# A change to a kernel

A Trainium2 kernel in raw Bass. Each change is traced through the code before it is run; then its result is given, and at the end why.

## The inputs

From the reference program:

~~~python
kernel_name = 'mk_audio_tower_d1_tok_aud1d1024_r4_da87fd'
~~~

The reference program's inputs, by name, type and shape:

~~~text
x: float32 [32, 1024]
L0_tok_W_h: float32 [512, 32]
L0_tok_b_h: float32 [512]
L0_tok_W_o: float32 [256, 512]
L0_tok_b_o: float32 [256]
L0_tok_W_r: float32 [256, 32]
L0_tok_b_r: float32 [256]
L0_attn_Wq: float32 [16, 16]
L0_attn_Wk: float32 [16, 16]
L0_attn_Wv: float32 [16, 16]
L0_attn_W_out: float32 [256, 256]
L0_attn_b_out: float32 [256]
L0_ffn_w_freq_real: float32 [256, 256]
L0_ffn_w_freq_imag: float32 [256, 256]
L0_ffn_bias: float32 [256]
~~~

## The kernel

This version passes the check below. Parts that the changes do not touch are left out, as marked.

~~~python
from contextlib import ExitStack
import concourse.bass as bass
import numpy as np
from concourse import mybir
F32 = mybir.dt.float32
BF16 = mybir.dt.bfloat16
ALU = mybir.AluOpType
ACT = mybir.ActivationFunctionType
AX_X = mybir.AxisListType.X
P = 128
BATCH, LENGTH = 32, 1024
PATCH = 16
TOK = LENGTH // PATCH
TERMS = 6
BIAS = TERMS * PATCH
HID = 512
NC = HID // P
D = 256
HEADS, HD = 16, 16
T = BATCH * TOK // P
GROUP = 4
HALF = D // P
QUADS = 4
EPS = 1e-5
# ... lines 25 to 27 left out
    cosine = np.cos(2 * np.pi * k * n / D)
    sine = np.sin(2 * np.pi * k * n / D)
    sine[0] = np.cos(np.pi * n[0])
# ... lines 31 to 40 left out
FOLDED = np.concatenate([np.arange(P), [P], np.arange(D - 1, P, -1)])
def audio_tower_kernel(nc, a, out):
    with ExitStack() as ctx:
        def sb(name, shape, dtype=F32):
            return ctx.enter_context(nc.sbuf_tensor(name, shape, dtype))
        def sem(name):
            return ctx.enter_context(nc.semaphore(name))
        ident = sb("ident", [P, P])
        ident16 = sb("ident16", [P, P], BF16)
        blocks = sb("blocks", [P, P])
        parity = sb("parity_sb", [P, 4])
        cosine = sb("cosine_sb", [P, D])
        sine = sb("sine_sb", [P, D])
        bh = sb("bh", [P, NC])
        br = sb("br", [P, HALF])
        bo = sb("bo", [P, HALF])
        wf_raw = sb("wf_raw", [P, NC + HALF, 2 * PATCH])
        wb = sb("wb", [P, NC + HALF, PATCH + 1])
        wb_part = [sb(f"wb_part{i}", [P, NC + HALF, PATCH + 1], BF16) for i in range(3)]
        wb_rest = [sb(f"wb_rest{i}", [P, NC + HALF, PATCH + 1]) for i in range(2)]
        w_terms = sb("w_terms", [P, NC + HALF, P], BF16)
        w_termsT = sb("w_termsT", [P, (NC + HALF) * P], BF16)
        wr_termsT = sb("wr_termsT", [P, D], BF16)
        wo_raw = sb("wo_raw", [P, HALF, HID])
        wout_raw = sb("wout_raw", [P, HALF, D])
        woT = sb("woT", [P, NC, D])
        woutT = sb("woutT", [P, HALF, D])
        wqk = sb("wqk", [HD, 3, HD])
        wrep = sb("wrep", [HD, 3, P])
        erep = sb("erep", [HD, P])
        score_w = sb("score_w", [P, P])
        wv_blocks = sb("wv_blocks", [P, P])
# ... lines 73 to 76 left out
        cols = sb("cols", [P, 4, P])
        halfway = sb("halfway", [P, 2, D])
        mix_w = sb("mix_w", [P, HALF, D])
        bout_bc = sb("bout_bc", [P, D])
        fbias_bc = sb("fbias_bc", [P, D])
        xs = sb("xs", [P, T, PATCH])
        x_part = [sb(f"x_part{i}", [P, T, PATCH], BF16) for i in range(3)]
        x_rest = [sb(f"x_rest{i}", [P, T, PATCH]) for i in range(2)]
        x_terms = sb("x_terms", [P, T, P], BF16)
        x_termsT = sb("x_termsT", [P, T * P], BF16)
        hidT = sb("hidT", [P, 2, HID])
        h_all = sb("h_all", [P, T, D])
        hb_all = sb("hb_all", [P, T, D])
        stats1 = sb("stats1", [P, T, 6])
        mv1 = sb("mv1", [P, T, 2])
        ve1 = sb("ve1", [P, T])
        rstd1 = sb("rstd1", [P, T])
        shift1 = sb("shift1", [P, T])
        half_neg = sb("half_neg", [P, T])
        xh = [sb(f"xh{i}", [P, D]) for i in range(2)]
        xblk = [sb(f"xblk{i}", [P, 2, D]) for i in range(2)]
        xT = sb("xT", [P, D])
        xzT = sb("xzT", [P, 2 * HALF, 2, TOK])
        qT = sb("qT", [P, HALF, P])
        rowmax = sb("rowmax", [P, QUADS, 4])
        probs = sb("probs", [P, QUADS, D])
# ... lines 103 to 117 left out
        bank = [ctx.enter_context(nc.psum_tensor(f"bank{i}", [P, 512], F32)) for i in range(8)]
        bank16 = [b[:].bitcast(BF16) for b in bank]
        HID_BANK, MIX_BANK = (0, 1), (5, 6)
        T1_BANK, SIDE_BANK, PROJ_BANK, PV_BANK = 4, 5, 6, 7
        x_loaded, w_loaded, wo_loaded = sem("x_loaded"), sem("w_loaded"), sem("wo_loaded")
        ident_loaded, att_loaded, wout_loaded, freq_loaded, bias_loaded = (
            sem("ident_loaded"), sem("att_loaded"), sem("wout_loaded"), sem("freq_loaded"), sem("bias_loaded"))
        const_set, wb_set, wb_split, x_split = sem("const_set"), sem("wb_set"), sem("wb_split"), sem("x_split")
        w_placed, x_placed = sem("w_placed"), sem("x_placed")
        w_turned, w_copied, x_turned, x_copied = sem("w_turned"), sem("w_copied"), sem("x_turned"), sem("x_copied")
        wo_turned, wo_copied = sem("wo_turned"), sem("wo_copied")
        reps_set, small_done, small_copied = sem("reps_set"), sem("small_done"), sem("small_copied")
        wout_turned, wout_copied, value_done, value_copied = (
            sem("wout_turned"), sem("wout_copied"), sem("value_done"), sem("value_copied"))
        rows_set, cols_set = sem("rows_set"), sem("cols_set")
        halfway_done, halfway_copied, mixw_done, mixw_copied = (
            sem("halfway_done"), sem("halfway_copied"), sem("mixw_done"), sem("mixw_copied"))
        hid_done, silu_done, mix_done = sem("hid_done"), sem("silu_done"), sem("mix_done")
        h_copied, hb_done, stats1_done, mv1_done, ve1_done, rstd1_done, shift1_done = (
# ... lines 137 to 150 left out
        x_tok = a["x"].rearrange("b (n f) -> (b n) f", f=PATCH).rearrange("(t p) f -> p t f", p=P)
        out_tok = out.rearrange("b n d -> (b n) d").rearrange("(t p) d -> p t d", p=P)
        def tile_of(tensor, t):
            return tensor[:, bass.ds(t, 1), :].rearrange("p o n -> p (o n)")
        def first(t, n):
            return isinstance(t, int) and t < n
        def at(i, n):
            return isinstance(i, int) and i == n
        def has(t):
            return not isinstance(t, int) or 0 <= t < T
        X_PARTS = ((0, 0, 3), (1, 3, 2), (2, 5, 1))
        W_PARTS = (0, 1, 2, 0, 1, 0)
        block = ctx.enter_context(nc.Block())
        @block.sync
        def _(sp):
            for g in range(2):
                tiles = slice(g * T // 2, (g + 1) * T // 2)
                sp.dma_start(xs[:, tiles, :], x_tok[:, tiles, :]).then_inc(x_loaded, 16)
            sp.dma_start(wo_raw[:], a["W_o"].rearrange("(c p) i -> p c i", p=P)).then_inc(wo_loaded, 16)
            for i, name in enumerate(("Wq", "Wk", "Wv")):
                sp.dma_start(wqk[:, i, :], a[name]).then_inc(att_loaded, 16)
            sp.dma_start(blocks[:], a["head_blocks"]).then_inc(att_loaded, 16)
            sp.dma_start(parity[:], a["parity"]).then_inc(att_loaded, 16)
            for name, dst in (("wr", fr), ("wi", fi)):
                sp.dma_start(dst[:], a[name].rearrange("(c p) n -> p c n", p=P)).then_inc(freq_loaded, 16)
            def store(t, par):
                sp.wait_ge(y_set, t + 1)
                sp.dma_start(tile_of(out_tok, t), y[par][:]).then_inc(y_stored[par], 16)
            with sp.Fori(0, T // 2) as u:
                store(2 * u, 0)
                store(2 * u + 1, 1)
            for par in range(2):
                sp.wait_ge(y_stored[par], 16 * (T // 2))
        @block.scalar
        def _(act):
            act.dma_start(wf_raw[:, 0:NC, :], a["W_h"].rearrange("(p c) f -> p c f", p=P)).then_inc(w_loaded, 16)
            act.dma_start(wf_raw[:, NC:, :], a["W_r"].rearrange("(p c) f -> p c f", p=P)).then_inc(w_loaded, 16)
            act.dma_start(bh[:], a["b_h"].rearrange("(p c) -> p c", p=P)).then_inc(w_loaded, 16)
            act.dma_start(br[:], a["b_r"].rearrange("(p c) -> p c", p=P)).then_inc(w_loaded, 16)
            act.dma_start(bo[:], a["b_o"].rearrange("(p c) -> p c", p=P)).then_inc(w_loaded, 16)
            act.dma_start(ident[:], a["identity"]).then_inc(ident_loaded, 16)
            act.dma_start(bout_bc[:], a["b_out"].partition_broadcast(P)).then_inc(bias_loaded, 16)
            act.dma_start(cosine[:], a["cosine"]).then_inc(freq_loaded, 16)
            act.dma_start(sine[:], a["sine"]).then_inc(freq_loaded, 16)
            act.dma_start(wout_raw[:], a["W_out"].rearrange("(c p) i -> p c i", p=P)).then_inc(wout_loaded, 16)
            act.dma_start(fbias_bc[:], a["bias"].partition_broadcast(P)).then_inc(bias_loaded, 16)
            act.wait_ge(const_set, 3)
            for part, slot, n in X_PARTS:
                act.wait_ge(x_split, 1 + 2 * part)
                nc.scalar.activation(
                    x_terms[:, :, slot * PATCH:(slot + n) * PATCH].rearrange("p t (n f) -> p t n f", n=n),
                    x_part[part][:].unsqueeze(2).to_broadcast([P, T, n, PATCH]), ACT.Copy).then_inc(x_placed, 1)
            for c in range(NC):
                act.wait_ge(wo_turned, c + 1)
                nc.scalar.activation(woT[:, c, :], bank[2 + c][:, 0:D], ACT.Copy).then_inc(wo_copied, 1)
            for c in range(HALF):
                act.wait_ge(wout_turned, c + 1)
                nc.scalar.activation(woutT[:, c, :], bank[2 + c][:, 0:D], ACT.Copy).then_inc(wout_copied, 1)
            for g in range(2):
                act.wait_ge(x_turned, g + 1)
                nc.scalar.activation(x_termsT[:, g * 1024:(g + 1) * 1024], bank16[6 + g], ACT.Copy).then_inc(x_copied, 1)
            def silu(t, par):
                act.wait_ge(hid_done, t + 1)
                if not first(t, 2):
                    act.wait_ge(mix_done, t - 1)
                nc.scalar.activation(hidT[:, par, :], bank[HID_BANK[par]][:], ACT.Silu).then_inc(silu_done, 1)
            def copy_h(t, par):
                act.wait_ge(mix_done, t + 1)
                nc.scalar.activation(tile_of(h_all, t), bank[MIX_BANK[par]][:, 0:D], ACT.Copy).then_inc(h_copied, 1)
            silu(0, 0)
            silu(1, 1)
            for c in range(HALF):
                act.wait_ge(value_done, c + 1)
                nc.scalar.activation(value_w[:, c, :], bank[2 + c][:, D:2 * D], ACT.Copy).then_inc(value_copied, 1)
            copy_h(0, 0)
            silu(2, 0)
            copy_h(1, 1)
            with act.Fori(1, T // 2 - 1) as u:
                silu(2 * u + 1, 1)
                copy_h(2 * u, 0)
                silu(2 * u + 2, 0)
                copy_h(2 * u + 1, 1)
            def normalize(t, par):
                act.wait_ge(shift1_done, (t // (T // 2) + 1) if isinstance(t, int) else 2)
                if not first(t, 2):
                    act.wait_ge(xblk_same, t - 1)
                    act.wait_ge(xblk_crossed, t - 1)
                nc.scalar.activation(xh[par][:], tile_of(h_all, t), ACT.Identity,
                                     bias=shift1[:, bass.ds(t, 1)], scale=rstd1[:, bass.ds(t, 1)]).then_inc(xh_set, 1)
            def spread_inverse(t):
                act.wait_ge(inv_done, t + 1)
                for half in range(HALF):
                    last = nc.scalar.activation(
                        inv_rows[:, half, :, :].rearrange("p (q e) d -> p q e d", e=2),
                        inv_sum[:, :, half, :].unsqueeze(3).to_broadcast([P, QUADS, 2, HD]), ACT.Copy)
                last.then_inc(inv_spread, 1)
            def exponent(t, j):
                act.wait_ge(shifted, QUADS * t + j + 1)
                nc.scalar.activation(probs[:, j, :], probs[:, j, :], ACT.Exp).then_inc(exp_done, 1)
            def copy_side(lo, hi, n):
                act.wait_ge(side_turned, n)
                nc.scalar.activation(sideT[:, lo:hi], bank[SIDE_BANK][:, lo:hi], ACT.Copy).then_inc(side_copied, 1)
            def copy_x(t):
                act.wait_ge(x1_turned, t + 1)
                nc.scalar.activation(xT[:], bank[T1_BANK][:, 0:D], ACT.Copy).then_inc(xT_copied, 1)
                for e in range(2):
                    nc.scalar.activation(xzT[:, :, e, :], bank[T1_BANK][:, 0:D].rearrange("p (g k) -> p g k", k=TOK),
                                         ACT.Copy, scale=parity[:, e:e + 1]).then_inc(xzT_copied, 1)
            def copy_q(t):
                act.wait_ge(q_done, t + 1)
                nc.scalar.activation(qT[:].rearrange("p a t -> p (a t)"), bank[PV_BANK][:, 0:D],
                                     ACT.Copy).then_inc(q_copied, 1)
            def copy_p(t, part):
                act.wait_ge(p_turned, 2 * t + part + 1)
                nc.scalar.activation(pT[:, 4 * part:4 * part + 4, :].rearrange("p a t -> p (a t)"),
                                     bank[(SIDE_BANK, T1_BANK)[part]][:], ACT.Copy).then_inc(p_copied, 1)
            def copy_halfway():
                act.wait_ge(halfway_done, 2)
                nc.scalar.activation(halfway[:].rearrange("p c n -> p (c n)"), bank[PROJ_BANK][:],
                                     ACT.Copy).then_inc(halfway_copied, 1)
            def copy_mix_weights():
                act.wait_ge(mixw_done, HALF)
                nc.scalar.activation(mix_w[:].rearrange("p c n -> p (c n)"), bank[SIDE_BANK][:],
                                     ACT.Copy, scale=1.0 / D).then_inc(mixw_copied, 1)
            def step(i, par):
                if has(i):
                    spread_inverse(i)
                if has(i + 2):
                    normalize(i + 2, par)
                if has(i) or has(i - 1):
                    copy_side(0 if has(i - 1) else D, 2 * D if has(i) else D, i + 1)
                if has(i + 1):
                    exponent(i + 1, 0)
                    exponent(i + 1, 1)
                if has(i + 2):
                    copy_x(i + 2)
                if has(i + 1):
                    exponent(i + 1, 2)
                    exponent(i + 1, 3)
                if at(i, -1):
                    copy_halfway()
                if at(i, 0):
                    copy_mix_weights()
                if has(i + 2):
                    copy_q(i + 2)
                if has(i + 1):
                    copy_p(i + 1, 0)
                    copy_p(i + 1, 1)
# ... lines 299 to 308 left out
                step(2 * u, 0)
                step(2 * u + 1, 1)
            for i in range(T - 2, T + 1):
                step(i, i % 2)
        @block.gpsimd
        def _(pool):
            nc.gpsimd.memset(w_terms[:], 0.0).then_inc(const_set, 1)
            nc.gpsimd.memset(x_terms[:, :, BIAS + 3:P], 0.0).then_inc(const_set, 1)
            nc.gpsimd.memset(x_terms[:, :, BIAS:BIAS + 3], 1.0).then_inc(const_set, 1)
            nc.gpsimd.memset(half_neg[:], -0.5).then_inc(const_set, 1)
            for i in range(2):
                nc.gpsimd.memset(xblk[i][:], 0.0).then_inc(const_set, 1)
            pool.wait_ge(const_set, 6)
            pool.wait_ge(bias_loaded, 32)
            def residual_bias(g):
                tiles = slice(GROUP * g, GROUP * (g + 1))
                pool.wait_ge(h_copied, GROUP * (g + 1))
                nc.gpsimd.tensor_tensor(hb_all[:, tiles, :], h_all[:, tiles, :],
                                        bout_bc[:].unsqueeze(1).to_broadcast([P, GROUP, D]),
                                        ALU.add).then_inc(hb_done, 1)
            def inv_std1(half):
                tiles = slice(T // 2 * half, T // 2 * (half + 1))
                pool.wait_ge(ve1_done, half + 1)
                nc.gpsimd.tensor_tensor(rstd1[:, tiles], ve1[:, tiles], half_neg[:, tiles],
                                        ALU.pow).then_inc(rstd1_done, 1)
# ... lines 334 to 336 left out
            residual_bias(2)
            def halve_sums(t, part):
                quads = slice(2 * part, 2 * part + 2)
                pr = probs[:, quads, :].rearrange("p q (h s k) -> p (q h) s k", s=2, k=TOK // 2)
                nc.gpsimd.tensor_tensor(half_sums[:, quads, :, :].rearrange("p q h k -> p (q h) k"),
                                        pr[:, :, 0, :], pr[:, :, 1, :], ALU.add).then_inc(half_sums_done, 1)
            def place_same(par):
                for b in range(2):
                    last = nc.gpsimd.tensor_scalar(
                        xblk[par][:, b, :].rearrange("p (g e d) -> p g e d", e=2, d=HD)[:, :, b, :],
                        xh[par][:].rearrange("p (g e d) -> p g e d", e=2, d=HD)[:, :, b, :],
                        parity[:, 2 + b:3 + b], 1.0, ALU.mult, ALU.mult)
                last.then_inc(xblk_same, 1)
            def inv_std2(t):
                pool.wait_ge(ve2_done, t + 1)
                if not first(t, 1):
                    pool.wait_ge(xh2_set, t)
                nc.gpsimd.tensor_tensor(rstd2[:], ve2[:], half_neg[:, 0:1], ALU.pow).then_inc(rstd2_done, 1)
            def add_bias(t, par):
                if not first(t, 2):
                    pool.wait_ge(y_set, t - 1)
                nc.gpsimd.tensor_tensor(h2b[par][:], h2[:], fbias_bc[:], ALU.add).then_inc(h2b_done, 1)
            def step(i, par):
                if has(i + 1):
                    pool.wait_ge(exp_done, QUADS * (i + 1) + 2)
                    if not first(i + 1, 1):
                        pool.wait_ge(sums_done, i + 1)
                    halve_sums(i + 1, 0)
                    if has(i + 2):
                        pool.wait_ge(xh_set, i + 3)
                        if has(i):
                            pool.wait_ge(pv_done, i + 1)
                    pool.wait_ge(exp_done, QUADS * (i + 1) + 4)
                    halve_sums(i + 1, 1)
                if has(i + 2):
                    place_same(par)
                if has(i):
                    inv_std2(i)
                    add_bias(i, par)
            pool.wait_ge(xh_set, 1)
            place_same(0)
            step(-1, 1)
# ... lines 379 to 388 left out
        def _(dve):
            dve.wait_ge(w_loaded, 80)
            nc.vector.tensor_copy(wb[:, :, 0:PATCH], wf_raw[:, :, 0:PATCH]).then_inc(wb_set, 1)
            nc.vector.tensor_reduce(wb[:, :, PATCH], wf_raw[:, :, PATCH:], AX_X, ALU.add).then_inc(wb_set, 1)
            nc.vector.tensor_tensor(br[:], br[:], bo[:], ALU.add).then_inc(wb_set, 1)
            dve.wait_ge(wb_set, 3)
            nc.vector.tensor_tensor(wb[:, 0:NC, PATCH], wb[:, 0:NC, PATCH], bh[:], ALU.add).then_inc(wb_set, 1)
            nc.vector.tensor_tensor(wb[:, NC:, PATCH], wb[:, NC:, PATCH], br[:], ALU.add).then_inc(wb_set, 1)
            def split(src, part, rest, done):
                nc.vector.tensor_copy(part[0][:], src[:]).then_inc(done, 1)
                dve.wait_ge(done, 1)
                nc.vector.tensor_tensor(rest[0][:], src[:], part[0][:], ALU.subtract).then_inc(done, 1)
                dve.wait_ge(done, 2)
                nc.vector.tensor_copy(part[1][:], rest[0][:]).then_inc(done, 1)
                dve.wait_ge(done, 3)
                nc.vector.tensor_tensor(rest[1][:], rest[0][:], part[1][:], ALU.subtract).then_inc(done, 1)
                dve.wait_ge(done, 4)
                nc.vector.tensor_copy(part[2][:], rest[1][:]).then_inc(done, 1)
            dve.wait_ge(wb_set, 5)
            split(wb, wb_part, wb_rest, wb_split)
            dve.wait_ge(x_loaded, 32)
            split(xs, x_part, x_rest, x_split)
            dve.wait_ge(wb_split, 5)
            dve.wait_ge(const_set, 1)
            for slot, part in enumerate(W_PARTS):
                nc.vector.tensor_copy(w_terms[:, :, slot * PATCH:(slot + 1) * PATCH], wb_part[part][:, :, 0:PATCH])
            for part in range(3):
                last = nc.vector.tensor_copy(w_terms[:, :, BIAS + part], wb_part[part][:, :, PATCH])
            last.then_inc(w_placed, 1)
            dve.wait_ge(ident_loaded, 16)
            nc.vector.tensor_copy(ident16[:], ident[:]).then_inc(w_placed, 1)
            dve.wait_ge(att_loaded, 80)
            nc.vector.tensor_copy(wrep[:].rearrange("p i (r d) -> p i r d", d=HD),
                                  wqk[:].unsqueeze(2).to_broadcast([HD, 3, P // HD, HD])).then_inc(reps_set, 1)
            nc.vector.tensor_copy(erep[:].rearrange("p (r d) -> p r d", d=HD),
                                  ident[0:HD, 0:HD].unsqueeze(1).to_broadcast([HD, P // HD, HD])).then_inc(reps_set, 1)
            dve.wait_ge(w_turned, 1)
            nc.vector.tensor_copy(w_termsT[:, 0:HID], bank16[0][:, 0:HID]).then_inc(w_copied, 1)
            dve.wait_ge(w_turned, 2)
            nc.vector.tensor_copy(wr_termsT[:].rearrange("f (p c) -> f c p", c=HALF),
                                  bank16[1][:, 0:D].rearrange("f (c p) -> f c p", c=HALF)).then_inc(w_copied, 1)
            dve.wait_ge(small_done, 1)
            nc.vector.scalar_tensor_tensor(score_w[:], bank[0][:, 0:P], float(D) ** -0.5, blocks[:],
                                           ALU.mult, ALU.mult).then_inc(small_copied, 1)
            dve.wait_ge(small_done, 2)
            nc.vector.tensor_tensor(wv_blocks[:], bank[1][:, 0:P], blocks[:], ALU.mult).then_inc(small_copied, 1)
            dve.wait_ge(freq_loaded, 64)
            nc.vector.tensor_tensor(rows[:, 0, :], fr[:, 0, :], fr[:, 1, :], ALU.add).then_inc(rows_set, 1)
            nc.vector.tensor_tensor(rows[:, 1, :], fi[:, 0, :], fi[:, 1, :], ALU.subtract).then_inc(rows_set, 1)
            nc.vector.tensor_tensor(rows[:, 2, :], fi[:, 0, :], fi[:, 1, :], ALU.add).then_inc(rows_set, 1)
            nc.vector.tensor_tensor(rows[:, 3, :], fr[:, 1, :], fr[:, 0, :], ALU.subtract).then_inc(rows_set, 1)
            dve.wait_ge(rows_set, 4)
            nc.vector.tensor_copy(rows[0:1, 0, :], fr[0:1, 0, :]).then_inc(rows_set, 1)
# ... lines 442 to 452 left out
            def statistics(half):
                with dve.Fori(T // 2 * half, T // 2 * (half + 1)) as t:
                    dve.wait_ge(h_copied, t + 1)
                    nc.vector.bn_stats(tile_of(stats1, t), tile_of(h_all, t)).then_inc(stats1_done, 1)
            def variance1(half):
                tiles = slice(T // 2 * half, T // 2 * (half + 1))
                dve.wait_ge(stats1_done, T // 2 * (half + 1))
                for t in range(T // 2 * half, T // 2 * (half + 1)):
                    nc.vector.bn_aggr(mv1[:, t, :], stats1[:, t, :]).then_inc(mv1_done, 1)
                dve.wait_ge(mv1_done, T // 2 * (half + 1))
                nc.vector.tensor_scalar(ve1[:, tiles], mv1[:, tiles, 1], EPS, None, ALU.add).then_inc(ve1_done, 1)
            def mean_shift(half):
                tiles = slice(T // 2 * half, T // 2 * (half + 1))
                dve.wait_ge(rstd1_done, half + 1)
                nc.vector.scalar_tensor_tensor(shift1[:, tiles], mv1[:, tiles, 0], -1.0, rstd1[:, tiles],
                                               ALU.mult, ALU.mult).then_inc(shift1_done, 1)
            statistics(0)
            variance1(0)
            mean_shift(0)
            statistics(1)
            def place_crossed(t, par):
                dve.wait_ge(xh_set, t + 1)
                for b in range(2):
                    e = 1 - b
                    last = nc.vector.tensor_copy(
                        xblk[par][TOK * e:TOK * e + TOK, b, :].rearrange("p (g e d) -> p g e d", e=2, d=HD)[:, :, e, :],
                        xh[par][TOK * b:TOK * b + TOK, :].rearrange("p (g e d) -> p g e d", e=2, d=HD)[:, :, e, :])
                last.then_inc(xblk_crossed, 1)
            def maximum(t, j):
                dve.wait_ge(scores_done, QUADS * t + j + 1)
                nc.vector.tensor_reduce(rowmax[:, j, :], bank[j][:, 0:D].rearrange("p (h k) -> p h k", k=TOK),
                                        AX_X, ALU.max).then_inc(max_done, 1)
            def shift(t, j):
                dve.wait_ge(max_done, QUADS * t + j + 1)
                nc.vector.tensor_tensor(probs[:, j, :].rearrange("p (h k) -> p h k", k=TOK),
                                        bank[j][:, 0:D].rearrange("p (h k) -> p h k", k=TOK),
                                        rowmax[:, j, :].unsqueeze(2).to_broadcast([P, 4, TOK]),
                                        ALU.subtract).then_inc(shifted, 1)
            def divide(t):
                dve.wait_ge(side_copied, t + 1)
                dve.wait_ge(pv_done, t + 1)
                nc.vector.tensor_tensor(onT[:].rearrange("p a t -> p (a t)"), bank[PV_BANK][:, 0:D],
                                        sideT[:, D:2 * D], ALU.mult).then_inc(on_set, 1)
            def finish(t, par):
                dve.wait_ge(h2b_done, t + 1)
                if not first(t, 2):
                    dve.wait_ge(y_stored[par], 16 * (t // 2) if isinstance(t, int) else (t - par) * 8)
                dve.wait_ge(freq_done, t + 1)
                nc.vector.tensor_tensor(y[par][:], bank[SIDE_BANK][:, 0:D], h2b[par][:], ALU.add).then_inc(y_set, 1)
            def residual(t):
                if not first(t, 1):
                    dve.wait_ge(h2b_done, t)
                dve.wait_ge(proj_done, t + 1)
                nc.vector.tensor_tensor(h2[:], bank[PROJ_BANK][:, 0:D], tile_of(hb_all, t), ALU.add).then_inc(h2_done, 1)
                dve.wait_ge(h2_done, t + 1)
                nc.vector.bn_stats(stats2[:], h2[:]).then_inc(stats2_done, 1)
                dve.wait_ge(stats2_done, t + 1)
            def variance(t):
                nc.vector.bn_aggr(mv2[:], stats2[:]).then_inc(mv2_done, 1)
                dve.wait_ge(mv2_done, t + 1)
                nc.vector.tensor_scalar(ve2[:], mv2[:, 1:2], EPS, None, ALU.add).then_inc(ve2_done, 1)
            def inverse_sums(t):
                dve.wait_ge(half_sums_done, 2 * t + 2)
                nc.vector.tensor_reduce(sums[:].rearrange("p q a e -> p (q a e)"),
                                        half_sums[:].rearrange("p q h k -> p (q h) k"), AX_X,
                                        ALU.add).then_inc(sums_done, 1)
                dve.wait_ge(sums_done, t + 1)
                nc.vector.reciprocal(inv_sum[:], sums[:]).then_inc(inv_done, 1)
            def norm2(t):
                dve.wait_ge(rstd2_done, t + 1)
                nc.vector.tensor_scalar(xh2[:], h2[:], mv2[:, 0:1], rstd2[:, 0:1],
                                        ALU.subtract, ALU.mult).then_inc(xh2_set, 1)
            def step(i, par):
                if has(i - 1):
                    finish(i - 1, 1 - par)
                if has(i):
                    residual(i)
                if has(i + 2):
                    place_crossed(i + 2, par)
                if has(i):
                    variance(i)
                if has(i + 1):
                    inverse_sums(i + 1)
                if has(i):
                    norm2(i)
                if has(i + 2):
                    maximum(i + 2, 0)
                if has(i + 2):
                    maximum(i + 2, 1)
                    shift(i + 2, 0)
                    maximum(i + 2, 2)
                    shift(i + 2, 1)
                    maximum(i + 2, 3)
                if has(i + 1):
                    divide(i + 1)
                if has(i + 2):
                    shift(i + 2, 2)
                    shift(i + 2, 3)
            dve.wait_ge(const_set, 6)
            step(-2, 0)
            variance1(1)
            step(-1, 1)
            mean_shift(1)
            dve.wait_ge(hb_done, T // GROUP)
            for i in range(0, 2):
                step(i, i % 2)
            with dve.Fori(1, T // 2 - 1) as u:
                step(2 * u, 0)
                step(2 * u + 1, 1)
            for i in range(T - 2, T + 1):
                step(i, i % 2)
        @block.tensor
        def _(pe):
            pe.wait_ge(w_placed, 2)
            for c in range(NC):
                last = pe.transpose(bank16[0][:, c * P:(c + 1) * P], w_terms[:, c, :], ident16[:])
            last.then_inc(w_turned, 1)
            for c in range(HALF):
                last = pe.transpose(bank16[1][:, c * P:(c + 1) * P], w_terms[:, NC + c, :], ident16[:])
            last.then_inc(w_turned, 1)
            pe.wait_ge(wo_loaded, 16)
            for c in range(NC):
                for k in range(HALF):
                    last = pe.transpose(bank[2 + c][:, k * P:(k + 1) * P], wo_raw[:, k, bass.ds(c, P, step=NC)],
                                        ident[:])
                last.then_inc(wo_turned, 1)
            pe.wait_ge(x_placed, 3)
            for t in range(T):
                last = pe.transpose(bank16[6 + t // 8][:, t % 8 * P:(t % 8 + 1) * P], x_terms[:, t, :], ident16[:])
                if t % 8 == 7:
                    last.then_inc(x_turned, 1)
            pe.wait_ge(reps_set, 2)
            pe.wait_ge(w_copied, 2)
            pe.matmul(bank[0][:, 0:P], wrep[:, 0, :], wrep[:, 1, :], start=True, stop=True).then_inc(small_done, 1)
            pe.matmul(bank[1][:, 0:P], erep[:], wrep[:, 2, :], start=True, stop=True).then_inc(small_done, 1)
            pe.wait_ge(wout_loaded, 16)
            pe.wait_ge(wo_copied, NC)
            for c in range(HALF):
                for k in range(HALF):
                    last = pe.transpose(bank[2 + c][:, k * P:(k + 1) * P], wout_raw[:, k, c * P:(c + 1) * P], ident[:])
                last.then_inc(wout_turned, 1)
            pe.wait_ge(small_copied, 2)
            pe.wait_ge(x_copied, 2)
            def hidden(t, par):
                if not first(t, 2):
                    pe.wait_ge(silu_done, t - 1)
                for c in range(NC):
                    last = pe.matmul(bank[HID_BANK[par]][:, c * P:(c + 1) * P], w_termsT[:, c * P:(c + 1) * P],
                                     x_termsT[:, bass.ds(t * P, P)], start=True, stop=True)
                last.then_inc(hid_done, 1)
            def mix(t, par):
                pe.wait_ge(silu_done, t + 1)
                if not first(t, 2):
                    pe.wait_ge(h_copied, t - 1)
                for c in range(NC):
                    pe.matmul(bank[MIX_BANK[par]][:, 0:D], hidT[:, par, c * P:(c + 1) * P], woT[:, c, :],
                              start=(c == 0), stop=False)
                pe.matmul(bank[MIX_BANK[par]][:, 0:D], x_termsT[:, bass.ds(t * P, P)], wr_termsT[:],
                          start=False, stop=True).then_inc(mix_done, 1)
            hidden(0, 0)
            hidden(1, 1)
            pe.wait_ge(wout_copied, HALF)
            for c in range(HALF):
                pe.matmul(bank[2 + c][:, D:2 * D], wv_blocks[:], woutT[:, c, :], start=True, stop=True).then_inc(value_done, 1)
            mix(0, 0)
            hidden(2, 0)
            mix(1, 1)
            with pe.Fori(1, T // 2 - 1) as u:
                hidden(2 * u + 1, 1)
                mix(2 * u, 0)
                hidden(2 * u + 2, 0)
                mix(2 * u + 1, 1)
            def scores(t):
                for j in range(QUADS):
# ... lines 627 to 662 left out
            def mix_freq(t):
                pe.wait_ge(side_copied, t + 2)
                for half in range(HALF):
                    last = pe.matmul(bank[SIDE_BANK][:, 0:D], sideT[:, half * P:(half + 1) * P], mix_w[:, half, :],
                                     start=(half == 0), stop=(half == HALF - 1))
                last.then_inc(freq_done, 1)
# ... lines 669 to 676 left out
            def turn_x(t, par):
# ... lines 678 to 683 left out
                last.then_inc(x1_turned, 1)
            def turn_p(t, part):
                pe.wait_ge(exp_done, QUADS * t + 2 * part + 2)
                if part == 0 and at(t, 1):
                    pe.wait_ge(mixw_copied, 1)
# ... lines 689 to 705 left out
            def rows_spectrum():
                pe.wait_ge(cols_set, 4)
                for c in range(2):
                    pe.matmul(bank[PROJ_BANK][:, c * D:(c + 1) * D], cols[:, 2 * c, :], cosine[:], start=True, stop=False)
                    pe.matmul(bank[PROJ_BANK][:, c * D:(c + 1) * D], cols[:, 2 * c + 1, :], sine[:], start=False,
                              stop=True).then_inc(halfway_done, 1)
            def cols_spectrum():
                pe.wait_ge(halfway_copied, 1)
                pe.wait_ge(side_copied, 1)
                for c in range(HALF):
                    pe.matmul(bank[SIDE_BANK][:, c * D:(c + 1) * D], halfway[:, 0, c * P:(c + 1) * P], cosine[:],
                              start=True, stop=False)
                    pe.matmul(bank[SIDE_BANK][:, c * D:(c + 1) * D], halfway[:, 1, c * P:(c + 1) * P], sine[:],
                              start=False, stop=True).then_inc(mixw_done, 1)
            def step(i, par):
                if has(i + 1):
                    pe.wait_ge(xzT_copied, 2 * (i + 2))
                    pe.wait_ge(q_copied, i + 2)
                    scores(i + 1)
                if has(i) or has(i - 1):
                    side(i)
                if has(i):
                    weigh(i, par)
                if has(i + 2):
                    turn_x(i + 2, par)
                if at(i, -1):
                    rows_spectrum()
                if at(i, 0):
                    cols_spectrum()
                if has(i - 1):
                    mix_freq(i - 1)
                if has(i):
                    project(i)
                if has(i + 2):
                    query(i + 2)
                if has(i + 1):
                    turn_p(i + 1, 0)
                    turn_p(i + 1, 1)
# ... lines 744 to 758 left out
_INS = {
# ... lines 760 to 764 left out
def kernel(**inputs):
# ... lines 766 to 773 left out
    for short, v in data.items():
        v = np.ascontiguousarray(v)
        arrays[f"in_{short}"] = v
        args[short] = nc.dram_tensor(f"in_{short}", v.shape, mybir.dt.from_np(v.dtype), kind="ExternalInput").ap()
    out = nc.dram_tensor("out_0", (BATCH, TOK, D), F32, kind="ExternalOutput").ap()
# ... lines 779 to 782 left out
~~~

## The check

Each version is built for the chip and then run in the instruction-level simulator with its race detector on. The run must end, and the outputs must be finite and agree with the reference within bounds. A version can fail by a data race, a semaphore race, a deadlock, NaN or inf, wrong values, a read of memory that it has not written, or a refusal by the build. The simulator fills memory that was never written with NaN and refuses most reads of bytes that still belong to an earlier tile.

## Change 1, to the kernel above

~~~diff
--- before.py
+++ after.py
@@ -12,7 +12,8 @@
 PATCH = 16
 TOK = LENGTH // PATCH
 TERMS = 6
-BIAS = TERMS * PATCH
+TERM = PATCH + 1
+STACK = TERMS * TERM
 HID = 512
 NC = HID // P
 D = 256
@@ -55,9 +56,8 @@
         br = sb("br", [P, HALF])
         bo = sb("bo", [P, HALF])
         wf_raw = sb("wf_raw", [P, NC + HALF, 2 * PATCH])
-        wb = sb("wb", [P, NC + HALF, PATCH + 1])
-        wb_part = [sb(f"wb_part{i}", [P, NC + HALF, PATCH + 1], BF16) for i in range(3)]
-        wb_rest = [sb(f"wb_rest{i}", [P, NC + HALF, PATCH + 1]) for i in range(2)]
+        wb = sb("wb", [P, NC + HALF, TERM])
+        wb_rest = [sb(f"wb_rest{i}", [P, NC + HALF, TERM]) for i in range(2)]
         w_terms = sb("w_terms", [P, NC + HALF, P], BF16)
         w_termsT = sb("w_termsT", [P, (NC + HALF) * P], BF16)
         wr_termsT = sb("wr_termsT", [P, D], BF16)
@@ -80,7 +80,6 @@
         bout_bc = sb("bout_bc", [P, D])
         fbias_bc = sb("fbias_bc", [P, D])
         xs = sb("xs", [P, T, PATCH])
-        x_part = [sb(f"x_part{i}", [P, T, PATCH], BF16) for i in range(3)]
         x_rest = [sb(f"x_rest{i}", [P, T, PATCH]) for i in range(2)]
         x_terms = sb("x_terms", [P, T, P], BF16)
         x_termsT = sb("x_termsT", [P, T * P], BF16)
@@ -93,6 +92,7 @@
         rstd1 = sb("rstd1", [P, T])
         shift1 = sb("shift1", [P, T])
         half_neg = sb("half_neg", [P, T])
+        warm = sb("warm", [P, 1])
         xh = [sb(f"xh{i}", [P, D]) for i in range(2)]
         xblk = [sb(f"xblk{i}", [P, 2, D]) for i in range(2)]
         xT = sb("xT", [P, D])
@@ -122,8 +122,10 @@
         x_loaded, w_loaded, wo_loaded = sem("x_loaded"), sem("w_loaded"), sem("wo_loaded")
         ident_loaded, att_loaded, wout_loaded, freq_loaded, bias_loaded = (
             sem("ident_loaded"), sem("att_loaded"), sem("wout_loaded"), sem("freq_loaded"), sem("bias_loaded"))
-        const_set, wb_set, wb_split, x_split = sem("const_set"), sem("wb_set"), sem("wb_split"), sem("x_split")
-        w_placed, x_placed = sem("w_placed"), sem("x_placed")
+        const_set, wb_set, ident16_set = sem("const_set"), sem("wb_set"), sem("ident16_set")
+        w_placed, w_rest_set, x_placed, x_rest_set = (
+            sem("w_placed"), sem("w_rest_set"), sem("x_placed"), sem("x_rest_set"))
+        x_late_copied = sem("x_late_copied")
         w_turned, w_copied, x_turned, x_copied = sem("w_turned"), sem("w_copied"), sem("x_turned"), sem("x_copied")
         wo_turned, wo_copied = sem("wo_turned"), sem("wo_copied")
         reps_set, small_done, small_copied = sem("reps_set"), sem("small_done"), sem("small_copied")
@@ -158,21 +160,27 @@
             return isinstance(i, int) and i == n
         def has(t):
             return not isinstance(t, int) or 0 <= t < T
-        X_PARTS = ((0, 0, 3), (1, 3, 2), (2, 5, 1))
-        W_PARTS = (0, 1, 2, 0, 1, 0)
+        X_SLOTS = (slice(0, 3), slice(3, 5), slice(5, 6))
+        W_SLOTS = (slice(1, 6, 2), slice(2, 5, 2), slice(0, 1))
+        x_slots = x_terms[:, :, 0:STACK].rearrange("p t (n f) -> p t n f", f=TERM)
+        w_slots = w_terms[:, :, 0:STACK].rearrange("p c (n f) -> p c n f", f=TERM)
         block = ctx.enter_context(nc.Block())
         @block.sync
         def _(sp):
-            for g in range(2):
-                tiles = slice(g * T // 2, (g + 1) * T // 2)
-                sp.dma_start(xs[:, tiles, :], x_tok[:, tiles, :]).then_inc(x_loaded, 16)
+            sp.dma_start(xs[:], x_tok).then_inc(x_loaded, 16)
+            sp.dma_start(ident[:], a["identity"]).then_inc(ident_loaded, 16)
             sp.dma_start(wo_raw[:], a["W_o"].rearrange("(c p) i -> p c i", p=P)).then_inc(wo_loaded, 16)
             for i, name in enumerate(("Wq", "Wk", "Wv")):
                 sp.dma_start(wqk[:, i, :], a[name]).then_inc(att_loaded, 16)
             sp.dma_start(blocks[:], a["head_blocks"]).then_inc(att_loaded, 16)
             sp.dma_start(parity[:], a["parity"]).then_inc(att_loaded, 16)
+            sp.dma_start(wout_raw[:], a["W_out"].rearrange("(c p) i -> p c i", p=P)).then_inc(wout_loaded, 16)
+            sp.dma_start(bout_bc[:], a["b_out"].partition_broadcast(P)).then_inc(bias_loaded, 16)
             for name, dst in (("wr", fr), ("wi", fi)):
                 sp.dma_start(dst[:], a[name].rearrange("(c p) n -> p c n", p=P)).then_inc(freq_loaded, 16)
+            sp.dma_start(cosine[:], a["cosine"]).then_inc(freq_loaded, 16)
+            sp.dma_start(sine[:], a["sine"]).then_inc(freq_loaded, 16)
+            sp.dma_start(fbias_bc[:], a["bias"].partition_broadcast(P)).then_inc(bias_loaded, 16)
             def store(t, par):
                 sp.wait_ge(y_set, t + 1)
                 sp.dma_start(tile_of(out_tok, t), y[par][:]).then_inc(y_stored[par], 16)
@@ -188,27 +196,22 @@
             act.dma_start(bh[:], a["b_h"].rearrange("(p c) -> p c", p=P)).then_inc(w_loaded, 16)
             act.dma_start(br[:], a["b_r"].rearrange("(p c) -> p c", p=P)).then_inc(w_loaded, 16)
             act.dma_start(bo[:], a["b_o"].rearrange("(p c) -> p c", p=P)).then_inc(w_loaded, 16)
-            act.dma_start(ident[:], a["identity"]).then_inc(ident_loaded, 16)
-            act.dma_start(bout_bc[:], a["b_out"].partition_broadcast(P)).then_inc(bias_loaded, 16)
-            act.dma_start(cosine[:], a["cosine"]).then_inc(freq_loaded, 16)
-            act.dma_start(sine[:], a["sine"]).then_inc(freq_loaded, 16)
-            act.dma_start(wout_raw[:], a["W_out"].rearrange("(c p) i -> p c i", p=P)).then_inc(wout_loaded, 16)
-            act.dma_start(fbias_bc[:], a["bias"].partition_broadcast(P)).then_inc(bias_loaded, 16)
-            act.wait_ge(const_set, 3)
-            for part, slot, n in X_PARTS:
-                act.wait_ge(x_split, 1 + 2 * part)
-                nc.scalar.activation(
-                    x_terms[:, :, slot * PATCH:(slot + n) * PATCH].rearrange("p t (n f) -> p t n f", n=n),
-                    x_part[part][:].unsqueeze(2).to_broadcast([P, T, n, PATCH]), ACT.Copy).then_inc(x_placed, 1)
-            for c in range(NC):
+            act.wait_ge(const_set, 1)
+            nc.scalar.activation(warm[:], half_neg[:, 0:1], ACT.Silu)
+            act.wait_ge(x_loaded, 16)
+            for part, src in enumerate((xs, *x_rest)):
+                n = X_SLOTS[part].stop - X_SLOTS[part].start
+                if part > 0:
+                    act.wait_ge(x_rest_set, part)
+                nc.scalar.activation(x_slots[:, :, X_SLOTS[part], 0:PATCH],
+                                     src[:].unsqueeze(2).to_broadcast([P, T, n, PATCH]), ACT.Copy).then_inc(x_placed, 1)
+            for g in range(2):
+                act.wait_ge(x_turned, g + 1)
+                nc.scalar.activation(x_termsT[:, g * HID:(g + 1) * HID], bank16[6 + g][:, 0:HID],
+                                     ACT.Copy).then_inc(x_copied, 1)
+            for c in range(2, NC):
                 act.wait_ge(wo_turned, c + 1)
                 nc.scalar.activation(woT[:, c, :], bank[2 + c][:, 0:D], ACT.Copy).then_inc(wo_copied, 1)
-            for c in range(HALF):
-                act.wait_ge(wout_turned, c + 1)
-                nc.scalar.activation(woutT[:, c, :], bank[2 + c][:, 0:D], ACT.Copy).then_inc(wout_copied, 1)
-            for g in range(2):
-                act.wait_ge(x_turned, g + 1)
-                nc.scalar.activation(x_termsT[:, g * 1024:(g + 1) * 1024], bank16[6 + g], ACT.Copy).then_inc(x_copied, 1)
             def silu(t, par):
                 act.wait_ge(hid_done, t + 1)
                 if not first(t, 2):
@@ -219,10 +222,10 @@
                 nc.scalar.activation(tile_of(h_all, t), bank[MIX_BANK[par]][:, 0:D], ACT.Copy).then_inc(h_copied, 1)
             silu(0, 0)
             silu(1, 1)
+            copy_h(0, 0)
             for c in range(HALF):
                 act.wait_ge(value_done, c + 1)
                 nc.scalar.activation(value_w[:, c, :], bank[2 + c][:, D:2 * D], ACT.Copy).then_inc(value_copied, 1)
-            copy_h(0, 0)
             silu(2, 0)
             copy_h(1, 1)
             with act.Fori(1, T // 2 - 1) as u:
@@ -312,13 +315,16 @@
                 step(i, i % 2)
         @block.gpsimd
         def _(pool):
-            nc.gpsimd.memset(w_terms[:], 0.0).then_inc(const_set, 1)
-            nc.gpsimd.memset(x_terms[:, :, BIAS + 3:P], 0.0).then_inc(const_set, 1)
-            nc.gpsimd.memset(x_terms[:, :, BIAS:BIAS + 3], 1.0).then_inc(const_set, 1)
             nc.gpsimd.memset(half_neg[:], -0.5).then_inc(const_set, 1)
+            nc.gpsimd.memset(w_terms[:, :, STACK:P], 0.0).then_inc(const_set, 1)
+            nc.gpsimd.memset(x_terms[:, :, STACK:P], 0.0).then_inc(const_set, 1)
+            nc.gpsimd.memset(x_slots[:, :, 0:3, PATCH], 1.0).then_inc(const_set, 1)
+            nc.gpsimd.memset(x_slots[:, :, 3:TERMS, PATCH], 0.0).then_inc(const_set, 1)
             for i in range(2):
                 nc.gpsimd.memset(xblk[i][:], 0.0).then_inc(const_set, 1)
-            pool.wait_ge(const_set, 6)
+            pool.wait_ge(ident_loaded, 16)
+            nc.gpsimd.tensor_copy(ident16[:], ident[:]).then_inc(ident16_set, 1)
+            pool.wait_ge(const_set, 7)
             pool.wait_ge(bias_loaded, 32)
             def residual_bias(g):
                 tiles = slice(GROUP * g, GROUP * (g + 1))
@@ -394,29 +400,29 @@
             dve.wait_ge(wb_set, 3)
             nc.vector.tensor_tensor(wb[:, 0:NC, PATCH], wb[:, 0:NC, PATCH], bh[:], ALU.add).then_inc(wb_set, 1)
             nc.vector.tensor_tensor(wb[:, NC:, PATCH], wb[:, NC:, PATCH], br[:], ALU.add).then_inc(wb_set, 1)
-            def split(src, part, rest, done):
-                nc.vector.tensor_copy(part[0][:], src[:]).then_inc(done, 1)
-                dve.wait_ge(done, 1)
-                nc.vector.tensor_tensor(rest[0][:], src[:], part[0][:], ALU.subtract).then_inc(done, 1)
-                dve.wait_ge(done, 2)
-                nc.vector.tensor_copy(part[1][:], rest[0][:]).then_inc(done, 1)
-                dve.wait_ge(done, 3)
-                nc.vector.tensor_tensor(rest[1][:], rest[0][:], part[1][:], ALU.subtract).then_inc(done, 1)
-                dve.wait_ge(done, 4)
-                nc.vector.tensor_copy(part[2][:], rest[1][:]).then_inc(done, 1)
+            def place_w(part, src):
+                n = len(range(*W_SLOTS[part].indices(TERMS)))
+                nc.vector.tensor_copy(w_slots[:, :, W_SLOTS[part], :],
+                                      src[:].unsqueeze(2).to_broadcast([P, NC + HALF, n, TERM])).then_inc(w_placed, 1)
+            def w_remainder(part, src):
+                dve.wait_ge(w_placed, part + 1)
+                nc.vector.tensor_tensor(wb_rest[part][:], src[:], w_slots[:, :, W_SLOTS[part].start, :],
+                                        ALU.subtract).then_inc(w_rest_set, 1)
+            def x_remainder(part, src):
+                dve.wait_ge(x_placed, part + 1)
+                nc.vector.tensor_tensor(x_rest[part][:], src[:], x_slots[:, :, X_SLOTS[part].start, 0:PATCH],
+                                        ALU.subtract).then_inc(x_rest_set, 1)
             dve.wait_ge(wb_set, 5)
-            split(wb, wb_part, wb_rest, wb_split)
-            dve.wait_ge(x_loaded, 32)
-            split(xs, x_part, x_rest, x_split)
-            dve.wait_ge(wb_split, 5)
-            dve.wait_ge(const_set, 1)
-            for slot, part in enumerate(W_PARTS):
-                nc.vector.tensor_copy(w_terms[:, :, slot * PATCH:(slot + 1) * PATCH], wb_part[part][:, :, 0:PATCH])
-            for part in range(3):
-                last = nc.vector.tensor_copy(w_terms[:, :, BIAS + part], wb_part[part][:, :, PATCH])
-            last.then_inc(w_placed, 1)
-            dve.wait_ge(ident_loaded, 16)
-            nc.vector.tensor_copy(ident16[:], ident[:]).then_inc(w_placed, 1)
+            place_w(0, wb)
+            w_remainder(0, wb)
+            x_remainder(0, xs)
+            dve.wait_ge(w_rest_set, 1)
+            place_w(1, wb_rest[0])
+            w_remainder(1, wb_rest[0])
+            dve.wait_ge(x_rest_set, 1)
+            x_remainder(1, x_rest[0])
+            dve.wait_ge(w_rest_set, 2)
+            place_w(2, wb_rest[1])
             dve.wait_ge(att_loaded, 80)
             nc.vector.tensor_copy(wrep[:].rearrange("p i (r d) -> p i r d", d=HD),
                                   wqk[:].unsqueeze(2).to_broadcast([HD, 3, P // HD, HD])).then_inc(reps_set, 1)
@@ -427,11 +433,18 @@
             dve.wait_ge(w_turned, 2)
             nc.vector.tensor_copy(wr_termsT[:].rearrange("f (p c) -> f c p", c=HALF),
                                   bank16[1][:, 0:D].rearrange("f (c p) -> f c p", c=HALF)).then_inc(w_copied, 1)
-            dve.wait_ge(small_done, 1)
-            nc.vector.scalar_tensor_tensor(score_w[:], bank[0][:, 0:P], float(D) ** -0.5, blocks[:],
+            for c in range(2):
+                dve.wait_ge(wo_turned, c + 1)
+                nc.vector.tensor_copy(woT[:, c, :], bank[2 + c][:, 0:D]).then_inc(wo_copied, 1)
+            dve.wait_ge(x_turned, 3)
+            nc.vector.tensor_copy(x_termsT[:, 2 * HID:], bank16[7]).then_inc(x_late_copied, 1)
+            dve.wait_ge(small_done, 2)
+            nc.vector.scalar_tensor_tensor(score_w[:], bank[4][:, 0:P], float(D) ** -0.5, blocks[:],
                                            ALU.mult, ALU.mult).then_inc(small_copied, 1)
-            dve.wait_ge(small_done, 2)
-            nc.vector.tensor_tensor(wv_blocks[:], bank[1][:, 0:P], blocks[:], ALU.mult).then_inc(small_copied, 1)
+            nc.vector.tensor_tensor(wv_blocks[:], bank[4][:, P:2 * P], blocks[:], ALU.mult).then_inc(small_copied, 1)
+            for c in range(HALF):
+                dve.wait_ge(wout_turned, c + 1)
+                nc.vector.tensor_copy(woutT[:, c, :], bank[2 + c][:, 0:D]).then_inc(wout_copied, 1)
             dve.wait_ge(freq_loaded, 64)
             nc.vector.tensor_tensor(rows[:, 0, :], fr[:, 0, :], fr[:, 1, :], ALU.add).then_inc(rows_set, 1)
             nc.vector.tensor_tensor(rows[:, 1, :], fi[:, 0, :], fi[:, 1, :], ALU.subtract).then_inc(rows_set, 1)
@@ -548,7 +561,7 @@
                 if has(i + 2):
                     shift(i + 2, 2)
                     shift(i + 2, 3)
-            dve.wait_ge(const_set, 6)
+            dve.wait_ge(const_set, 7)
             step(-2, 0)
             variance1(1)
             step(-1, 1)
@@ -563,10 +576,20 @@
                 step(i, i % 2)
         @block.tensor
         def _(pe):
-            pe.wait_ge(w_placed, 2)
+            def turn_stacks(t0, n, to):
+                for t in range(t0, t0 + n):
+                    last = pe.transpose(bank16[to][:, (t - t0) * P:(t - t0 + 1) * P], x_terms[:, t, :], ident16[:])
+                last.then_inc(x_turned, 1)
+            pe.wait_ge(ident_loaded, 16)
+            pe.wait_ge(const_set, 5)
+            pe.wait_ge(ident16_set, 1)
+            pe.wait_ge(w_placed, 3)
             for c in range(NC):
                 last = pe.transpose(bank16[0][:, c * P:(c + 1) * P], w_terms[:, c, :], ident16[:])
             last.then_inc(w_turned, 1)
+            pe.wait_ge(x_placed, 3)
+            turn_stacks(0, 4, 6)
+            turn_stacks(4, 4, 7)
             for c in range(HALF):
                 last = pe.transpose(bank16[1][:, c * P:(c + 1) * P], w_terms[:, NC + c, :], ident16[:])
             last.then_inc(w_turned, 1)
@@ -576,23 +599,6 @@
                     last = pe.transpose(bank[2 + c][:, k * P:(k + 1) * P], wo_raw[:, k, bass.ds(c, P, step=NC)],
                                         ident[:])
                 last.then_inc(wo_turned, 1)
-            pe.wait_ge(x_placed, 3)
-            for t in range(T):
-                last = pe.transpose(bank16[6 + t // 8][:, t % 8 * P:(t % 8 + 1) * P], x_terms[:, t, :], ident16[:])
-                if t % 8 == 7:
-                    last.then_inc(x_turned, 1)
-            pe.wait_ge(reps_set, 2)
-            pe.wait_ge(w_copied, 2)
-            pe.matmul(bank[0][:, 0:P], wrep[:, 0, :], wrep[:, 1, :], start=True, stop=True).then_inc(small_done, 1)
-            pe.matmul(bank[1][:, 0:P], erep[:], wrep[:, 2, :], start=True, stop=True).then_inc(small_done, 1)
-            pe.wait_ge(wout_loaded, 16)
-            pe.wait_ge(wo_copied, NC)
-            for c in range(HALF):
-                for k in range(HALF):
-                    last = pe.transpose(bank[2 + c][:, k * P:(k + 1) * P], wout_raw[:, k, c * P:(c + 1) * P], ident[:])
-                last.then_inc(wout_turned, 1)
-            pe.wait_ge(small_copied, 2)
-            pe.wait_ge(x_copied, 2)
             def hidden(t, par):
                 if not first(t, 2):
                     pe.wait_ge(silu_done, t - 1)
@@ -609,14 +615,30 @@
                               start=(c == 0), stop=False)
                 pe.matmul(bank[MIX_BANK[par]][:, 0:D], x_termsT[:, bass.ds(t * P, P)], wr_termsT[:],
                           start=False, stop=True).then_inc(mix_done, 1)
+            pe.wait_ge(w_copied, 1)
+            pe.wait_ge(x_copied, 1)
             hidden(0, 0)
+            pe.wait_ge(w_copied, 2)
             hidden(1, 1)
+            pe.wait_ge(x_copied, 2)
+            turn_stacks(8, 8, 7)
+            pe.wait_ge(wo_copied, NC)
+            pe.wait_ge(reps_set, 2)
+            pe.matmul(bank[4][:, 0:P], wrep[:, 0, :], wrep[:, 1, :], start=True, stop=True).then_inc(small_done, 1)
+            pe.matmul(bank[4][:, P:2 * P], erep[:], wrep[:, 2, :], start=True, stop=True).then_inc(small_done, 1)
+            pe.wait_ge(wout_loaded, 16)
+            for c in range(HALF):
+                for k in range(HALF):
+                    last = pe.transpose(bank[2 + c][:, k * P:(k + 1) * P], wout_raw[:, k, c * P:(c + 1) * P], ident[:])
+                last.then_inc(wout_turned, 1)
+            mix(0, 0)
+            pe.wait_ge(small_copied, 2)
             pe.wait_ge(wout_copied, HALF)
             for c in range(HALF):
                 pe.matmul(bank[2 + c][:, D:2 * D], wv_blocks[:], woutT[:, c, :], start=True, stop=True).then_inc(value_done, 1)
-            mix(0, 0)
             hidden(2, 0)
             mix(1, 1)
+            pe.wait_ge(x_late_copied, 1)
             with pe.Fori(1, T // 2 - 1) as u:
                 hidden(2 * u + 1, 1)
                 mix(2 * u, 0)
~~~

### Trace

1. Hunks in order.
 - Constants: `BIAS` goes; `TERM` = 17 and `STACK` = 102 arrive.
 - Buffers: `wb_part` and `x_part` go, `warm` [P, 1] arrives; `wb` and `wb_rest` keep their shape.
 - Semaphores: `wb_split` and `x_split` go; `ident16_set`, `w_rest_set`, `x_rest_set`, `x_late_copied` arrive.
 - Views: `x_slots` and `w_slots` over columns 0:102 of each stack.
 - Sync queue: one `xs` load, then `ident`, and the loads of `wout_raw`, `bout_bc`, `cosine`, `sine`, `fbias_bc` moved from ACT.
 - ACT: warm Silu, term placement into `x_slots`, half-bank `x_termsT` copies, `woT` for c = 2, 3 only, `copy_h(0, 0)` ahead of the value copies.
 - Pool: seven `const_set` increments in a new order, and the `ident16` copy.
 - DVE: `place_w`, `w_remainder`, `x_remainder`; `woT` for c = 0, 1, the late `x_termsT`, `woutT`, small products from bank 4; the waits on `ident_loaded`, `x_loaded` and `const_set` 1 go.
 - PE: `turn_stacks`, and a new order over banks 0 to 7.

2. Do the term pairs still match? `X_SLOTS` gives x parts 0,0,0,1,1,2 in slots 0 to 5. `W_SLOTS` gives w part 0 in slots 1, 3, 5, part 1 in 2, 4, part 2 in 0. The pairs are x0w2, x0w0, x0w1, x1w0, x1w1, x2w0, the same six products as before. Bias column 16 has x = 1 in slots 0 to 2, meeting w2, w0, w1, and x = 0 in slots 3 to 5. The sum is unchanged apart from order.

3. Is every stack byte written before PE reads it? `w_terms`: columns 0:102 come from three `place_w` calls of 17 columns per slot, columns 102:128 from the memset. `x_terms`: columns 0 to 15 of each slot from ACT, column 16 from two memsets, the tail from a memset. PE waits `const_set` 5, counting half_neg 1, w tail 2, x tail 3, ones 4, zeros 5. It then waits `w_placed` 3 and `x_placed` 3. The memset bytes are disjoint from those ACT and DVE write, so the dropped `const_set` wait on DVE costs nothing here.

4. The remainder chain. `place_w(0, wb)` makes `w_placed` 1, and `w_remainder(0)` waits for it and makes `w_rest_set` 1. `x_remainder(0, xs)` waits `x_placed` 1, which ACT raises only after `x_loaded` 16, so DVE's read of `xs` is ordered. ACT part 1 waits `x_rest_set` 1, and DVE's `x_remainder(1)` waits `x_rest_set` 1 and `x_placed` 2. ACT part 2 waits `x_rest_set` 2. `place_w(2)` follows `w_rest_set` 2. There is no cycle. Shapes are [P, 6, n, 17] and [P, 16, n, 16] on both sides, SBUF to SBUF.

5. Banks 6 and 7. `turn_stacks(0, 4, 6)` and `(4, 4, 7)` fill 512 bf16 columns each. ACT copies them for `x_turned` 1 and 2. PE waits `x_copied` 2 before `turn_stacks(8, 8, 7)` refills bank 7 with 1024 bf16 columns, exactly 2 KiB. DVE copies that at `x_turned` 3 into columns 1024:2048. Tiles 0 to 2 need only `x_copied` 1, and the loop starts after `x_late_copied` 1. `mix(1, 1)` writes bank 6 after `x_copied` 1. All closed.

6. Banks 0 to 5. `hidden(0, 0)` writes bank 0 after `w_copied` 1 and `hidden(1, 1)` writes bank 1 after `w_copied` 2. The W_o transposes use banks 2 to 5; `pe.wait_ge(wo_copied, NC)` needs all four increments, two from ACT and two from DVE, whichever comes first. Only then are bank 4 (small products), banks 2 and 3 (W_out) and bank 5 (`mix(0, 0)`) reused. DVE reads bank 4 at `small_done` 2, after both matmuls, so no collision with the second arises. Value matmuls wait `small_copied` 2 and `wout_copied` 2 before writing banks 2 and 3.

7. Could the new orders deadlock? ACT issues x copies, `woT` 2 and 3, `silu(0)`, `silu(1)`, `copy_h(0)`, then the value copies. PE issues `hidden(0)`, `hidden(1)`, the late stacks, small products, W_out, `mix(0)`, then value. `copy_h(0)` needs `mix(0)`, which precedes the value matmuls. DVE needs `x_turned` 3 before the small products, also PE's order. Each wait is met by earlier work.

8. Who reads `ident`, and after which wait? PE waits `ident_loaded` 16. Pool waits `ident_loaded` 16 before the `ident16` copy. DVE still runs `nc.vector.tensor_copy(erep[:]..., ident[0:HD, 0:HD]...)`. Before the change, `dve.wait_ge(ident_loaded, 16)` stood above it for the `ident16` copy; that pair was removed together. What remains above `erep` is `w_loaded` 80, the `wb_set`, `w_placed`, `w_rest_set`, `x_placed` and `x_rest_set` waits, and `att_loaded` 80.

9. Does any of these carry `ident_loaded` indirectly? `w_placed` and `w_rest_set` are DVE's own. `x_placed` comes from ACT, which has waited only `const_set` 1, `x_loaded` 16 and `x_rest_set`. `const_set` 1 is Pool's first memset, before Pool's `ident_loaded` wait. The first PE semaphore DVE waits on is `w_turned` 1, after the `erep` copy. So no compute path does.

10. Does `att_loaded` 80 order it, since `ident` is issued on the same queue ahead of those five loads? The Trainium skill's DMA page says completion is not FIFO per issuing engine and that the order an author has is the DMA's own completion semaphore; the same queue is no substitute. It also says a semaphore increment lands after earlier writes of that SDMA engine. The later loads spread over all 16 engines, so silicon may well have `ident` in place. A detector that orders by semaphores sees the DMA write of `ident` and DVE's read of partitions 0:16 with nothing between them.

11. Other moved loads: `bias_loaded` 32, `freq_loaded` 64 and `wout_loaded` 16 keep their totals and waits. `warm` reads `half_neg` after `const_set` 1, its memset. The later waits at 7 match seven increments. The deciding lines of `side`, `scores`, `turn_x` and the like are partly left out, and nothing rests on them.

12. Weighing: values, banks, counts and order of progress close. One access stays open, the `erep` copy reading `ident` with only `att_loaded` above it. It would be reported as a data race in the setup phase, before any output. The doubt is whether the check treats one DMA queue as ordered; if it does, the version would pass.

Verdict before the run: it fails with a data race (chance of passing: 27 in 100).

### Result

The version passed the check.

## Why change 1 passed

A near version failed with a data race:

~~~text
PsumBankConflict: PSUM bank conflict (core 0): DVE READ(bank4) and the earlier PE WRITE(bank4) both use PSUM bank 4, partitions 0-31, and nothing orders them: the earlier instruction is PE instruction #40 and engine DVE is only synchronized with PE instructions through #39.
Prior Instruction I-1044 :  PE Matmult out=[dt.float32@bank4_set+128:[[512, 128], [1, 128]]] in=[dt.float32@wrep_set+256:[[384, 16], [1, 128]], dt.float32@erep_set:[[128, 16], [1, 128]]] start_tensor_calc=True stop_tensor_calc=True tile_size=(32, 128) tile_position=(0, 0)  update:S[small_done]++1
[cut]
~~~

From that version to this one:

~~~diff
--- before.py
+++ after.py
@@ -439,8 +439,7 @@
             dve.wait_ge(x_turned, 3)
             nc.vector.tensor_copy(x_termsT[:, 2 * HID:], bank16[7]).then_inc(x_late_copied, 1)
-            dve.wait_ge(small_done, 1)
+            dve.wait_ge(small_done, 2)
             nc.vector.scalar_tensor_tensor(score_w[:], bank[4][:, 0:P], float(D) ** -0.5, blocks[:],
                                            ALU.mult, ALU.mult).then_inc(small_copied, 1)
-            dve.wait_ge(small_done, 2)
             nc.vector.tensor_tensor(wv_blocks[:], bank[4][:, P:2 * P], blocks[:], ALU.mult).then_inc(small_copied, 1)
             for c in range(HALF):
~~~

One place where the change could break was bank 4. The change puts both small products there, at `bank[4][:, 0:P]` and `bank[4][:, P:2 * P]`; the earlier kernel had them in `bank[0]` and `bank[1]`, and that separation made `dve.wait_ge(small_done, 1)` enough for the first read. With one bank, DVE's first read could run while PE still writes the second product. The line that keeps it right is `dve.wait_ge(small_done, 2)`, now above `scalar_tensor_tensor`: PE increments `small_done` once per matmul, so 2 means both writes are complete.

The near version waited for 1 only before its first read, and for 2 only before the second. Its message names the DVE read of bank 4 against PE instruction #40, the matmul writing `bank4_set+128` from `erep_set`, with DVE synchronized only through #39. The columns are disjoint, yet the rule goes by bank and quadrant. It comes from the message, and the Trainium skill's PSUM page agrees: a read and a write of one bank × quadrant by two engines at once collide whatever their columns.

The copy into `erep` reads `ident` under `att_loaded` 80 alone, and the detector accepted it. Likely it takes the earlier DMA on the sync queue as landed by then; no message says so.

The trace in hindsight. Step 10 decided the forecast and went wrong. It assumed that a detector sees nothing between the load of `ident` and the DVE read, although it had quoted the fact that points the other way. `sp.dma_start(ident[:], a["identity"])` comes before `sp.dma_start(blocks[:], ...)` and `sp.dma_start(parity[:], ...)` on one queue. All three destinations have 128 partitions, so by the DMA page each uses 16 engines. Five loads make `att_loaded` reach 80 only when every increment has arrived, and each engine's increment lands after its earlier writes, those of `ident` included. The page's warning concerns a later DMA on fewer engines, which is not this case. Its general rule still asks for the first DMA's own semaphore. The chip was not run.

Steps 8 and 9 are right that no compute path carries `ident_loaded` to DVE. Step 6 closed the bank 4 risk correctly, with both matmuls counted, but the last step gave it no weight.

To carry over. When two products are moved into one PSUM bank, check that the reader waits for both writes, or that the second write waits for the read, even at disjoint columns. When a DMA's own wait is dropped, count the engines of the later DMA on that queue before calling the read unordered.
